# Top-2 routing pipeline: expert-rank PSUM placement and its synchronisation, spread of the row scatters over four steps, and step-loop bounds

A Trainium2 kernel in raw Bass, reviewed for correctness before it was run.

## The reference

~~~python
import numpy as np
import jax
import jax.numpy as jnp
def _softmax(x, axis=-1):
    return jax.nn.softmax(x, axis=axis)
def _gelu(x):
    return jax.nn.gelu(x, approximate=True)
def _silu(x):
    return jax.nn.silu(x)
def _sigmoid(x):
    return jax.nn.sigmoid(x)
def _layernorm(x, axis=-1, eps=1e-05):
    m = jnp.mean(x, axis=axis, keepdims=True)
    v = jnp.var(x, axis=axis, keepdims=True)
    return (x - m) / jnp.sqrt(v + eps)
def _scatter_add(tgt, idx, src, axis=0):
    return tgt.at[idx].add(src)
def _segment_sum(src, seg, n):
    return jax.ops.segment_sum(src, seg, n)
kernel_name = 'mk_adj_ffn_d1_adj_r2_cf4da2'
def setup_inputs(seed: int=0):
    np.random.seed(seed)
    _w = jnp.asarray
    def _rec_inputs():
        import jax
        import jax.numpy as jnp
        _gk = jax.random.key(seed)
        x = -0.000929 + 1 * jax.random.normal(jax.random.fold_in(_gk, 1), (64, 128, 128), jnp.float32)
        _w = (1.0 + jnp.arange(128, dtype=jnp.float32)) ** (-0.5)
        _w = _w / _w.mean()
        _pij = jnp.clip(0.125 * _w[:, None] * _w[None, :], 0.0, 1.0)
        _a = jax.random.uniform(jax.random.fold_in(_gk, 2), (64, 128, 128)) < _pij
        _a = jnp.logical_or(_a, jnp.eye(128, dtype=bool))
        _af = _a.astype(jnp.float32)
        adj = _af
        return (x, adj)
    x, adj = _rec_inputs()
    def _L0_gnn_setup():
        import jax, jax.numpy as jnp
        import numpy as np
        B, N = (1, 2048)
        D_IN, D_OUT, H = (128, 128, 8)
        HD = D_OUT // H
        NEG = -9000000000000000.0
        def _xavier(key, shape):
            lim = np.sqrt(6.0 / (shape[0] + shape[1])).astype(np.float32)
            return jax.random.uniform(key, shape, jnp.float32, -lim, lim)
        key = jax.random.key(seed)
        ks = jax.random.split(key, 8)
        x = jax.random.normal(ks[0], (B, N, D_IN), jnp.float32)
        adj = (jax.random.uniform(ks[1], (B, N, N)) < 0.05).astype(jnp.float32)
        idx = jnp.arange(N)
        adj = adj.at[:, idx, idx].set(1.0)
        Wq = _xavier(ks[2], (D_IN, D_OUT))
        bq = jnp.zeros((D_OUT,), jnp.float32)
        Wk = _xavier(ks[3], (D_IN, D_OUT))
        bk = jnp.zeros((D_OUT,), jnp.float32)
        Wv = _xavier(ks[4], (D_IN, D_OUT))
        bv = jnp.zeros((D_OUT,), jnp.float32)
        Wo = _xavier(ks[5], (D_OUT, D_OUT))
        bo = jnp.zeros((D_OUT,), jnp.float32)
        return dict(x=x, adj=adj, Wq=Wq, bq=bq, Wk=Wk, bk=bk, Wv=Wv, bv=bv, Wo=Wo, bo=bo)
    _L0_gnn_all = _L0_gnn_setup()
    _L0_gnn_in = {k: v for k, v in _L0_gnn_all.items() if k in ('Wq', 'bq', 'Wk', 'bk', 'Wv', 'bv', 'Wo', 'bo')}
    del _L0_gnn_all
    def _L0_ffn_setup():
        import jax, jax.numpy as jnp
        import numpy as np
        D_MODEL = 128
        N_EXPERTS = 16
        HIDDEN = 256
        SCALE = 0.02
        key = jax.random.key(seed)
        ks = jax.random.split(key, 5)
        x = jax.random.normal(ks[0], (4, 4096, D_MODEL), dtype=jnp.float32)
        gate_w = jax.random.normal(ks[1], (D_MODEL, N_EXPERTS), dtype=jnp.float32) * SCALE
        gate_b = jnp.zeros((N_EXPERTS,), dtype=jnp.float32)
        w1 = jax.random.normal(ks[2], (N_EXPERTS, D_MODEL, HIDDEN), dtype=jnp.float32) * SCALE
        w2 = jax.random.normal(ks[3], (N_EXPERTS, D_MODEL, HIDDEN), dtype=jnp.float32) * SCALE
        w3 = jax.random.normal(ks[4], (N_EXPERTS, HIDDEN, D_MODEL), dtype=jnp.float32) * SCALE
        return {'x': x, 'gate_w': gate_w, 'gate_b': gate_b, 'w1': w1, 'w2': w2, 'w3': w3}
    _L0_ffn_all = _L0_ffn_setup()
    _L0_ffn_in = {k: v for k, v in _L0_ffn_all.items() if k in ('gate_w', 'gate_b', 'w1', 'w2', 'w3')}
    del _L0_ffn_all
    return {'x': x, 'adj': adj, 'L0_gnn_Wq': _L0_gnn_in['Wq'], 'L0_gnn_bq': _L0_gnn_in['bq'], 'L0_gnn_Wk': _L0_gnn_in['Wk'], 'L0_gnn_bk': _L0_gnn_in['bk'], 'L0_gnn_Wv': _L0_gnn_in['Wv'], 'L0_gnn_bv': _L0_gnn_in['bv'], 'L0_gnn_Wo': _L0_gnn_in['Wo'], 'L0_gnn_bo': _L0_gnn_in['bo'], 'L0_ffn_gate_w': _L0_ffn_in['gate_w'], 'L0_ffn_gate_b': _L0_ffn_in['gate_b'], 'L0_ffn_w1': _L0_ffn_in['w1'], 'L0_ffn_w2': _L0_ffn_in['w2'], 'L0_ffn_w3': _L0_ffn_in['w3']}
def reference(x, adj, L0_gnn_Wq, L0_gnn_bq, L0_gnn_Wk, L0_gnn_bk, L0_gnn_Wv, L0_gnn_bv, L0_gnn_Wo, L0_gnn_bo, L0_ffn_gate_w, L0_ffn_gate_b, L0_ffn_w1, L0_ffn_w2, L0_ffn_w3):
    import jax
    import jax.numpy as jnp
    def _L0_gnn_ref(x, adj, Wq, bq, Wk, bk, Wv, bv, Wo, bo):
        import jax, jax.numpy as jnp
        import numpy as np
        B, N = (1, 2048)
        D_IN, D_OUT, H = (128, 128, 8)
        HD = D_OUT // H
        NEG = -9000000000000000.0
        def _xavier(key, shape):
            lim = np.sqrt(6.0 / (shape[0] + shape[1])).astype(np.float32)
            return jax.random.uniform(key, shape, jnp.float32, -lim, lim)
        b, n, _ = x.shape
        def split_heads(t):
            return t.reshape(b, n, H, HD).transpose(0, 2, 1, 3)
        q = split_heads(x @ Wq + bq)
        k = split_heads(x @ Wk + bk)
        v = split_heads(x @ Wv + bv)
        scores = jnp.einsum('bhqd,bhkd->bhqk', q, k) / np.float32(np.sqrt(HD))
        scores = jnp.where(adj[:, None, :, :] > 0, scores, jnp.float32(NEG))
        attn = jax.nn.softmax(scores, axis=-1)
        out = jnp.einsum('bhqk,bhkd->bhqd', attn, v)
        out = out.transpose(0, 2, 1, 3).reshape(b, n, D_OUT)
        return out @ Wo + bo
    def _L0_ffn_ref(x, gate_w, gate_b, w1, w2, w3):
        import jax, jax.numpy as jnp
        import numpy as np
        D_MODEL = 128
        N_EXPERTS = 16
        HIDDEN = 256
        SCALE = 0.02
        n_experts = w1.shape[0]
        logits = jnp.einsum('bsd,de->bse', x, gate_w) + gate_b
        probs = jax.nn.softmax(logits, axis=-1)
        top_probs, top_idx = jax.lax.top_k(probs, 2)
        top_probs = top_probs / jnp.sum(top_probs, axis=-1, keepdims=True)
        dispatch = jnp.sum(jax.nn.one_hot(top_idx, n_experts, dtype=x.dtype) * top_probs[..., None], axis=-2)
        h1 = jnp.einsum('bsd,edh->bseh', x, w1)
        h2 = jnp.einsum('bsd,edh->bseh', x, w2)
        hidden = jax.nn.silu(h1) * h2
        expert_out = jnp.einsum('bseh,eho->bseo', hidden, w3)
        return jnp.einsum('bseo,bse->bso', expert_out, dispatch)
    x = x + _L0_gnn_ref(_layernorm(x, axis=-1), adj, L0_gnn_Wq, L0_gnn_bq, L0_gnn_Wk, L0_gnn_bk, L0_gnn_Wv, L0_gnn_bv, L0_gnn_Wo, L0_gnn_bo)
    x = x + _L0_ffn_ref(_layernorm(x, axis=-1), L0_ffn_gate_w, L0_ffn_gate_b, L0_ffn_w1, L0_ffn_w2, L0_ffn_w3)
    return x
_drawn_inputs = setup_inputs
def setup_inputs(seed=0):
    import zlib
    import numpy as np
    out = dict(_drawn_inputs(seed))
    spreads = {'L0_gnn_bq': (0.0, 0.295),
     'L0_gnn_bk': (0.0, 0.8),
     'L0_gnn_bv': (0.0, 0.1),
     'L0_gnn_bo': (0.0, 0.1),
     'L0_ffn_gate_b': (0.0, 0.8)}
    factors = {'L0_ffn_gate_w': 8.0, 'L0_ffn_w1': 8.0, 'L0_ffn_w2': 8.0, 'L0_ffn_w3': 8.0}
    for name, (base, spread) in spreads.items():
        noise = np.random.default_rng([zlib.crc32(name.encode()), seed]).standard_normal(out[name].shape)
        drawn = base * np.exp(spread * noise) if base else spread * noise
        out[name] = jnp.asarray(drawn.astype(out[name].dtype))
    for name, factor in factors.items():
        out[name] = (out[name] * factor).astype(out[name].dtype)
    return out
~~~

## The kernel before

This version passed the check below.

Parts that the change does not touch are left out, as marked.

~~~python
from contextlib import ExitStack
import concourse.bass as bass
from concourse import mybir
F32 = mybir.dt.float32
F32R = mybir.dt.float32r
BF16 = mybir.dt.bfloat16
I32 = mybir.dt.int32
U32 = mybir.dt.uint32
ALU = mybir.AluOpType
ACT = mybir.ActivationFunctionType
AX = mybir.AxisListType
P = 128
EPS = 1e-5
NEG = -9000000000000000.0
QUAD = 4
def static(v):
    return isinstance(v, int)
def wait(eng, sem, count):
    if not static(count) or count > 0:
        eng.wait_ge(sem, count)
def graph_attention_moe(nc, x, adj, wq, bq, wk, bk, wv, bv, wo, bo, gate_w, gate_b, w1, w2, w3, out):
    G, N, D = x.shape
    E, _, HID = w1.shape
    HEADS = 8
    HD = D // HEADS
    assert N == P and D == P and HID == 2 * P and HD == 16 and G % QUAD == 0
    QSCALE = float(HD) ** -0.5
    TOKENS = G * N
    TOPK = 2
    REGION = TOKENS + P
    ROW = D + 2
    NT_MAX = TOPK * TOKENS // P + E - 1
    RING = 16
    NT = -(-NT_MAX // RING) * RING
    FILL_ROW = E * REGION
    UP, DOWN = 2 * HID, 2 * D
    CHUNK = 4
    PAIRS = 8
    LAG = 4
    TILE_LOOP = RING + LAG
    NCHUNK = G // CHUNK
    X_FIRST = min(3 * CHUNK, G)
    STATS, APPLY, XT, QKV = 5, 4, 3, 2
    T_FIRST = -STATS
    T_LOOP = 14
    T_LOOP_END = T_LOOP + (G - STATS - T_LOOP) // QUAD * QUAD
    T_LAST = G - QUAD + 13
    assert T_LOOP_END > T_LOOP
    PIECE = E * UP // 64
    SPLIT_FIRST = X_FIRST - 2
    SPLIT_STEPS = T_LOOP_END - SPLIT_FIRST + (E * UP - (T_LOOP_END - SPLIT_FIRST) * PIECE) // (2 * PIECE)
    assert E * UP == G * N and UP == 2 * DOWN and SPLIT_FIRST < T_LOOP and SPLIT_FIRST + SPLIT_STEPS < T_LAST
    assert (T_LOOP_END - SPLIT_FIRST) % 2 == 0
    xs = nc.dram_tensor("slots", (E * REGION + P, ROW), F32, kind="Internal").ap()
    ys = nc.dram_tensor("expert_rows", (TOPK * TOKENS, D), F32, kind="Internal").ap()
    with ExitStack() as ctx:
        def sb(name, shape, dt=F32):
            return ctx.enter_context(nc.sbuf_tensor(name, shape, dt))
        def sem(name):
            return ctx.enter_context(nc.semaphore(name))
        bank = [ctx.enter_context(nc.psum_tensor(f"bank{i}", [P, 512], F32)) for i in range(8)]
        score_bank, pt_bank, misc_bank = bank[0:4], bank[4:6], bank[6:8]
        with ExitStack() as first_use:
            adj_all = first_use.enter_context(nc.sbuf_tensor("adj_all", [P, G * N], F32))
            w12_sb = first_use.enter_context(nc.sbuf_tensor("w12_sb", [P, E * UP], F32))
# ... lines 66 to 73 left out
        ident, neg_ident = sb("ident", [P, P]), sb("neg_ident", [P, P], BF16)
        before_bf, ones_bf = sb("before_bf", [P, P], BF16), sb("ones_bf", [P, P], BF16)
        head_of, parity = sb("head_of", [P, HEADS]), sb("parity", [P, 2])
        bk_parity, bq_scaled = sb("bk_parity", [P, 2]), sb("bq_scaled", [P, 1])
# ... lines 78 to 90 left out
        top_f = sb("top_f", [P, QUAD * TOPK])
        onehot, chosen = sb("onehot", [P, QUAD, TOPK, E]), sb("chosen", [P, QUAD, E], BF16)
        gap, gap_exp, gap_den = sb("gap", [P, QUAD]), sb("gap_exp", [P, QUAD]), sb("gap_den", [P, QUAD])
        gates = sb("gates", [P, QUAD, TOPK])
# ... lines 95 to 117 left out
        s = {n: sem(n) for n in (
# ... lines 119 to 125 left out
            "x2T_psum", "x2T_done", "logit_psum", "logit_done",
            "top_val_done", "top_idx_done", "top_f_done", "onehot_done", "chosen_done", "gap_done", "gap_exp_done",
            "rank_psum", "place_done", "free_done", "place_hot_done", "slot_done", "gap_den_done", "gate1_done",
            "gates_done", "rows_made", "row_data", "dest_done",
            "counts_done", "free_i_done", "counts_psum", "nt_a", "nt_i", "nt_f", "upto_psum", "upto_done", "jump_done",
# ... lines 131 to 139 left out
        def wait_apart(eng, semaphore, count):
            if static(count) and count <= 0:
                return
            eng.wait_ge(semaphore, count)
# ... lines 144 to 148 left out
        def live(g):
            return not static(g) or 0 <= g < G
        def upto(count, most=G):
            return min(count, most) if static(count) else count
        def run_steps(eng, step):
            for t in range(T_FIRST, T_LOOP):
                step(t, t % QUAD)
            with eng.Fori(T_LOOP, T_LOOP_END - QUAD + 1, QUAD) as t:
                for k in range(QUAD):
                    step(t + k, (T_LOOP + k) % QUAD)
            for t in range(T_LOOP_END, T_LAST + 1):
                step(t, t % QUAD)
        def run_tiles(eng, tile_step):
            first, last = -2, NT + 3
            start = TILE_LOOP
            end = start + (NT - 2 - start) // RING * RING
            for t in range(first, start):
                tile_step(t, t % RING)
            with eng.Fori(start, end - RING + 1, RING) as t:
                for k in range(RING):
                    tile_step(t + k, (start + k) % RING)
            for t in range(end, last):
                tile_step(t, t % RING)
        def piece_of(t):
            i = t - SPLIT_FIRST
            if not static(i):
                return bass.ds(i * PIECE, PIECE)
            late = max(t - T_LOOP_END, 0)
            first = (i + late) * PIECE
            return slice(first, first + (2 if t >= T_LOOP_END else 1) * PIECE) if 0 <= i < SPLIT_STEPS else None
        SCATTER_STEPS = {3: (11, (0,)), 0: (12, (1,)), 1: (13, (2, 3)), 2: (0, ())}
        def quad_of(t, offset):
            if static(t):
                q = (t - offset) // QUAD
                return q if 0 <= q < G // QUAD else None
            return t
        def quad_count(t, offset, each=1):
            if static(t):
                return each * ((t - offset) // QUAD + 1)
            return (t - (offset - QUAD)) * each // QUAD if each % QUAD else (t - (offset - QUAD)) * (each // QUAD)
        block = ctx.enter_context(nc.Block())
        @block.sync
        def _(sp):
            x_v = x.rearrange("g n d -> n g d")
            adj_v = adj.rearrange("g n m -> n g m")
            xa = x_all[:, :].rearrange("p (g d) -> p g d", d=D)
            aa = adj_all[:, :].rearrange("p (g d) -> p g d", d=N)
            sp.dma_start(xa[:, 0:X_FIRST, :], x_v[:, 0:X_FIRST, :]).then_inc(s["x_first_loaded"], 16)
            for dst, src in ((wq_sb, wq), (wk_sb, wk), (wv_sb, wv), (wo_sb, wo), (gw_sb, gate_w)):
# ... lines 198 to 225 left out
            def load_tile(t, u, first_lap):
                if not first_lap:
                    wait_apart(sp, tile_scattered[u], t - u)
                row = sp.value_load(row_at[0:1, bass.ds(t, 1)], min_val=0, max_val=FILL_ROW)
# ... lines 230 to 248 left out
        def _(pool):
# ... lines 250 to 263 left out
            g_.iota(tile_iota[:, :], [[1, NT]], base=0, channel_multiplier=0, allow_small_or_imprecise_dtypes=True)
            g_.iota(tile_row0[:, :], [[P, NT]], base=0, channel_multiplier=0, allow_small_or_imprecise_dtypes=True)
            g_.iota(dest[:, :, :], [[TOPK * P, QUAD], [1, TOPK]], base=0, channel_multiplier=TOPK,
                    allow_small_or_imprecise_dtypes=True).then_inc(s["const_zeroed"], 1)
            pool.wait_ge(s["const_zeroed"], 1)
            g_.affine_select(out=ident[:, :], in_=ident[:, :], compare_op=ALU.not_equal, fill=1.0, base=0,
                             pattern=[[-1, P]], channel_multiplier=1)
            g_.affine_select(out=before_bf[:, :], in_=before_bf[:, :], compare_op=ALU.is_gt, fill=0.0, base=0,
                             pattern=[[1, P]], channel_multiplier=-1)
            g_.affine_select(out=upto16[:, :], in_=upto16[:, :], compare_op=ALU.is_ge, fill=0.0, base=0,
# ... lines 274 to 282 left out
            def step(t, k):
                if live(t + STATS) or live(t - 2):
                    b = (k + 1) % 2
                    if live(t + STATS):
# ... lines 287 to 295 left out
                if live(g):
                    pool.wait_ge(s["xn_done"], g + 1)
                    g_.tensor_tensor(cols(x_all, g), cols(x_all, g), bo_bc[:, :], ALU.add).then_inc(s["x_bo_done"], 1)
                offset, us = SCATTER_STEPS[k]
                if k in (3, 1) and quad_of(t, offset) is not None:
                    q, half = quad_count(t, offset), slice(0, 2) if k == 3 else slice(2, 4)
                    made = (t - 9) // 2
                    if k == 3:
                        pool.wait_ge(s["gates_done"], q)
                        pool.wait_ge(s["slot_done"], q)
                        wait_apart(pool, s["dest_done"], quad_count(t, offset + QUAD))
                    for u in range(half.start, half.stop):
                        wait_apart(pool, scattered[u], quad_count(t, offset + QUAD, 16 * TOPK))
                    g_.tensor_copy(rows[:, half, :, D], gates[:, half, :])
                    g_.tensor_copy(rows[:, half, :, D + 1].bitcast(I32), dest[:, half, :])
                    g_.tensor_copy(slot_out[:, half, :], slot[:, half, :]).then_inc(s["rows_made"], 1)
                    wait_apart(pool, s["rows_made"], made)
                    if k == 1:
                        g_.tensor_scalar(dest[:, :, :], dest[:, :, :], float(QUAD * P * TOPK), None, ALU.add
                                         ).then_inc(s["dest_done"], 1)
                if us and quad_of(t, offset) is not None:
                    for u in us:
                        g = t - offset + u if static(t) else t + (u - offset)
                        wait_apart(pool, s["row_data"], g + 1)
                        for c in range(TOPK):
                            g_.indirect_dma_start(
                                out=xs, out_offset=bass.IndirectOffsetOnAxis(ap=slot_out[:, u, c:c + 1], axis=0),
                                in_=rows[:, u, c, :], in_offset=None,
                                bounds_check=FILL_ROW - 1, oob_is_err=False).then_inc(scattered[u], 16)
            run_steps(pool, step)
            def scatter_tile(t, u):
                wait_apart(pool, s["tile_out_done"], t + 1)
                g_.indirect_dma_start(
                    out=ys, out_offset=bass.IndirectOffsetOnAxis(ap=tile_in[:, u, D + 1:D + 2].bitcast(I32), axis=0),
                    in_=tile_out[:, u, :], in_offset=None,
                    bounds_check=TOPK * TOKENS - 1, oob_is_err=False).then_inc(tile_scattered[u], 16)
            with pool.Fori(0, NT - RING + 1, RING) as t:
                for u in range(RING):
                    scatter_tile(t + u, u)
        @block.vector
        def _(dve):
# ... lines 337 to 350 left out
            dve.wait_ge(s["x_first_loaded"], 16)
            def mark_absent(first, last):
                v.tensor_scalar(no_edge[:, first * N:last * N], adj_all[:, first * N:last * N], 0.0, None, ALU.is_le
                                ).then_inc(s["mask_done"], 1)
            def route_top2(t, k):
# ... lines 356 to 359 left out
                if k == 3:
                    if quad_of(t, 11) is not None:
                        dve.wait_ge(s["gap_exp_done"], quad_count(t, 11))
                    v.tensor_tensor(gap[:, :], top_val[:, :, 1], top_val[:, :, 0], ALU.subtract
                                    ).then_inc(s["gap_done"], 1)
            def route_onehot(t):
                dve.wait_ge(s["top_idx_done"], t - 4)
                v.tensor_copy(top_f[:, :].rearrange("p (u c) -> p u c", c=TOPK), top_idx[:, :, 0:TOPK]
                              ).then_inc(s["top_f_done"], 1)
                dve.wait_ge(s["top_f_done"], quad_count(t, 8))
                v.tensor_tensor(onehot[:, :, :, :].rearrange("p u c e -> p (u c) e"),
                                expert_iota[:, :].unsqueeze(1).to_broadcast([P, QUAD * TOPK, E]),
                                top_f[:, :].unsqueeze(2).to_broadcast([P, QUAD * TOPK, E]), ALU.is_equal
                                ).then_inc(s["onehot_done"], 1)
                dve.wait_ge(s["onehot_done"], quad_count(t, 8))
                v.tensor_tensor(chosen[:, :, :], onehot[:, :, 0, :], onehot[:, :, 1, :], ALU.add
                                ).then_inc(s["chosen_done"], 1)
            def route_places(t, misc):
                q = quad_count(t, 10)
                rank = misc[:, 256:256 + (QUAD + 1) * E].rearrange("p (u e) -> p u e", e=E)
                dve.wait_ge(s["rank_psum"], q)
                wait(dve, s["free_done"], quad_count(t, 10 + QUAD))
                v.tensor_tensor(place[:, :, :], rank[:, 0:QUAD, :],
                                next_free[:, :].unsqueeze(1).to_broadcast([P, QUAD, E]), ALU.add
                                ).then_inc(s["place_done"], 1)
                dve.wait_ge(s["place_done"], q)
                v.tensor_tensor(next_free[:, :], rank[:, QUAD, :], next_free[:, :], ALU.add).then_inc(s["free_done"], 1)
            def route_slots(t):
                q = quad_count(t, 10)
# ... lines 389 to 391 left out
                dve.wait_ge(s["place_hot_done"], q)
                wait(dve, s["rows_made"], quad_count(t, 10 + QUAD, 2))
                with nc.allow_low_precision(reason="whole numbers below 2^24, exact in float32 and int32"):
                    v.tensor_reduce(slot[:, :, :].rearrange("p u c -> p (u c)"),
                                    place_hot[:, :, :, :].rearrange("p u c e -> p (u c) e"), AX.X, ALU.add
                                    ).then_inc(s["slot_done"], 1)
            def route_gates(t):
                q = quad_count(t, 9)
                wait(dve, s["rows_made"], quad_count(t, 9 + QUAD, 2))
                dve.wait_ge(s["gap_exp_done"], q)
                v.tensor_scalar(gap_den[:, :], gap_exp[:, :], 1.0, None, ALU.add).then_inc(s["gap_den_done"], 1)
# ... lines 403 to 411 left out
            def step(t, k):
# ... lines 413 to 421 left out
                def row_max(h):
                    dve.wait_ge(s["score_psum"], 2 * t + h + 1)
                    v.tensor_reduce(neg_max[:, k % 2, 4 * h:4 * h + 4],
                                    score_bank[2 * (k % 2) + h][:, :].rearrange("p (a n) -> p a n", a=4),
                                    AX.X, ALU.max, negate=True).then_inc(s["max_done"], 1)
                if live(t):
                    row_max(0)
# ... lines 429 to 437 left out
                if live(g):
                    dve.wait_ge(s["pt_psum"], 2 * g + 1)
                    wait(dve, s["pv_psum"], 2 * (g - 1) + 1)
                    v.tensor_copy(probsT[:, 0:4, :], pt_bank[0][:, :].rearrange("p (h n) -> p h n", h=4)
                                  ).then_inc(s["pt0_done"], 1)
# ... lines 443 to 450 left out
                if live(g):
                    dve.wait_ge(s["wo_psum"], g + 1)
                    dve.wait_ge(s["x_bo_done"], g + 1)
                    v.tensor_tensor(cols(x_all, g), m0[:, 0:D], cols(x_all, g), ALU.add).then_inc(s["x2_done"], 1)
                g = t + STATS
                if live(g):
                    b = (k + STATS) % 2
                    v.bn_stats(stats[:, 0, :], cols(x_all, g)).then_inc(s["stats1_done"], 1)
                if live(t - 2):
                    wait_apart(dve, s["x2_done"], t - 1)
                    v.bn_stats(stats[:, 1, :], cols(x_all, t - 2)).then_inc(s["stats2_done"], 1)
                if live(g):
                    wait_apart(dve, s["stats1_done"], g + 1)
                    v.bn_aggr(mean_var[:, b, 0, :], stats[:, 0, :]).then_inc(s["mv1_done"], 1)
                g = t - 2
                if live(g):
                    wait_apart(dve, s["stats2_done"], g + 1)
                    v.bn_aggr(mean_var[:, (k + 1) % 2, 1, :], stats[:, 1, :]).then_inc(s["mv2_done"], 1)
                if live(t):
                    row_max(1)
                g = t - 4
                if live(g):
                    dve.wait_ge(s["logit_psum"], g + 1)
                    wait(dve, s["x2T_psum"], upto(t - 2))
                    if k == 2 and quad_of(t, 10) is not None:
                        dve.wait_ge(s["rank_psum"], quad_count(t, 10))
                    v.tensor_tensor(logits[:, k, :], m1[:, P:P + E], gb_bc[:, :], ALU.add).then_inc(s["logit_done"], 1)
                g = t - 3
                if live(g):
                    dve.wait_ge(s["x2T_psum"], g + 1)
                    v.tensor_copy(x2T[:, :], m1[:, 0:P]).then_inc(s["x2T_done"], 1)
                if k == 2 and quad_of(t, 10) is not None:
                    route_places(t, m1)
                g = t - 1
                if live(g):
                    o_ps = m0[:, 0:HEADS * (HD + 1)].rearrange("p (h d) -> p h d", h=HEADS)
                    dve.wait_ge(s["pv_psum"], 2 * g + 2)
                    v.reciprocal(recip_sum[:, :], o_ps[:, :, HD]).then_inc(s["recip_done"], 1)
                    dve.wait_ge(s["recip_done"], g + 1)
                    wait(dve, s["oT_psum"], g)
                    v.tensor_tensor(o_norm[:, :].rearrange("p (h d) -> p h d", h=HEADS), o_ps[:, :, 0:HD],
                                    recip_sum[:, :].unsqueeze(2).to_broadcast([P, HEADS, HD]), ALU.mult
                                    ).then_inc(s["o_done"], 1)
                g = t - 2
                if live(g):
                    b = (k + 1) % 2
                    dve.wait_ge(s["rstd_done"], t - T_FIRST + 1)
                    wait(dve, s["x2T_psum"], g - 3)
                    wait(dve, s["x2n_kept"], g - 3)
                    v.tensor_scalar(x2n[:, (k + 2) % 4, :], cols(x_all, g), mean_var[:, b, 1, 0:1], rstd[:, b, 1:2],
                                    ALU.subtract, ALU.mult).then_inc(s["x2n_done"], 1)
                if piece_of(t - 1) is not None:
                    split_lo(t - 1)
                if k == 0 and quad_of(t, 8) is not None:
                    route_onehot(t)
                if live(t - 4):
                    route_top2(t, k)
                if k == 1 and quad_of(t, 9) is not None:
                    route_gates(t)
                if k == 2 and quad_of(t, 10) is not None:
                    route_slots(t)
            run_steps(dve, step)
            dve.wait_ge(s["free_done"], G // QUAD)
            v.tensor_copy(next_free_i[:, :], next_free[:, :]).then_inc(s["free_i_done"], 1)
            v.tensor_tensor(counts[:, :], next_free[:, :], region_base[:, :], ALU.subtract).then_inc(s["counts_done"], 1)
# ... lines 516 to 536 left out
            def tile_step(t, k):
# ... lines 538 to 550 left out
                g = t - 1
                if not static(g) or 0 <= g < NT:
                    b = (k + 1) % 2
                    dve.wait_ge(s["hT_psum"], g + 1)
# ... lines 555 to 565 left out
        def _(act):
            a = nc.scalar
            act.wait_ge(s["const_dve"], 1)
            def step(t, k):
                m0, m1 = misc_bank[k % 2], misc_bank[(k + 1) % 2]
                def exps(h):
                    act.wait_ge(s["max_done"], 2 * t + h + 1)
# ... lines 573 to 579 left out
                if live(g):
                    act.wait_ge(s["oT_psum"], g + 1)
                    a.copy(o_T[:, :], m1[:, 0:P]).then_inc(s["oT_done"], 1)
                if live(t):
                    exps(0)
                g = t - 1
                if live(g):
                    act.wait_ge(s["pt_psum"], 2 * g + 2)
                    wait(act, s["pv_psum"], 2 * (g - 1) + 2)
                    a.copy(probsT[:, 4:8, :], pt_bank[1][:, :].rearrange("p (h n) -> p h n", h=4)
                           ).then_inc(s["pt1_done"], 1)
                g = t + XT
                if live(g):
                    act.wait_ge(s["xT_psum"], g + 1)
                    wait(act, s["qkv_psum"], g - 1)
                    a.copy(xnT[:, (k + XT) % 2, :], m1[:, 0:P]).then_inc(s["xnT_done"], 1)
                if live(t):
                    exps(1)
                g = t - 3
                if live(g):
                    act.wait_ge(s["x2n_done"], g + 1)
                    a.copy(kept_at(g), x2n[:, (k + 1) % 4, :]).then_inc(s["x2n_kept"], 1)
                offset, us = SCATTER_STEPS[k]
                if us and quad_of(t, offset) is not None:
                    for u in us:
                        g = t - offset + u if static(t) else t + (u - offset)
                        act.wait_ge(s["x2n_kept"], g + 1)
                        if not static(g) or g >= QUAD:
                            act.wait_ge(scattered[u], quad_count(t, offset + QUAD, 16 * TOPK))
                        a.copy(rows[:, u, :, 0:D], kept_at(g).unsqueeze(1).to_broadcast([P, TOPK, D])
                               ).then_inc(s["row_data"], 1)
                if k == 1 and quad_of(t, 9) is not None:
                    q = quad_count(t, 9)
                    act.wait_ge(s["gap_done"], q)
                    wait(act, s["gates_done"], quad_count(t, 9 + QUAD))
                    a.activation(gap_exp[:, :], gap[:, :], ACT.Exp).then_inc(s["gap_exp_done"], 1)
                piece = piece_of(t)
                if piece is not None:
                    if static(t) and t == SPLIT_FIRST:
                        act.wait_ge(s["experts_loaded"], 16 * 4)
                        act.wait_ge(s["mask_done"], 2)
                    a.copy(w12_hi[:, piece], w12_sb[:, piece]).then_inc(s["w12_hi_done"], 1)
                g = t + QKV
                if live(g):
# ... lines 624 to 626 left out
                    for par in range(2):
                        a.activation(k_parity[:, b, par, :], m1[:, P:2 * P], ACT.Identity,
                                     bias=bk_parity[:, par:par + 1], scale=parity[:, par:par + 1])
                    a.activation(qT[:, b, :], m1[:, 0:P], ACT.Identity, bias=bq_scaled[:, :], scale=QSCALE)
                    wait(act, s["pv_psum"], 2 * (g - 4) + 2)
                    a.copy(v_aug[:, (k + QKV) % 4, :, 0:HD], m1[:, 2 * P:3 * P].rearrange("p (h d) -> p h d", h=HEADS)
                           ).then_inc(s["qkv_done"], 1)
            run_steps(act, step)
            def tile_step(t, k):
                g = t + 1
                if not static(g) or 0 <= g < NT:
                    b = (k + 1) % 2
                    act.wait_ge(s["tile_T_psum"], g + 1)
                    wait(act, s["gemm1_psum"], g - 1)
                    a.copy(tile_T_hi[:, b, :], bank[6 + b][:, 0:P]).then_inc(s["tile_T_hi_done"], 1)
                if not static(t) or 0 <= t < NT:
                    b = k % 2
                    act.wait_ge(s["gemm1_psum"], t + 1)
                    wait(act, s["hidden_done"], t - 1)
                    a.activation(silu[:, b, :], bank[b][:, 0:HID], ACT.Silu).then_inc(s["silu_done"], 1)
                g = t - 3
                if not static(g) or 0 <= g < NT:
                    u = (k - 3) % RING
                    act.wait_ge(s["gemm2_psum"], g + 1)
                    if not static(g) or g >= RING:
                        act.wait_ge(tile_scattered[u], g - u)
                    a.activation(tile_out[:, u, :], bank[4 + (k + 1) % 2][:, 0:D], ACT.Copy,
# ... lines 654 to 658 left out
        def _(pe):
            mm, tr = nc.tensor.matmul, nc.tensor.transpose
            pe.wait_ge(s["const_dve"], 1)
            mm(misc_bank[0][:, 0:D], bv_cols[:, :], wo_sb[:, :], start=True, stop=True).then_inc(s["bias_psum"], 1)
            pe.wait_ge(s["bias_done"], 1)
            def step(t, k):
                m0, m1 = misc_bank[k % 2], misc_bank[(k + 1) % 2]
                def scores(h):
# ... lines 667 to 670 left out
                    for j in range(2):
                        last = mm(at[:, 2 * j * P:2 * (j + 1) * P], q_pairs[:, k % 2, 2 * h + j, :],
                                  k_parity[:, k % 2, :, :].rearrange("p a n -> p (a n)"), start=False, stop=(j == 1))
                    last.then_inc(s["score_psum"], 1)
                def transpose_probs(h):
                    g = t - 1
                    pe.wait_ge(s["exp_done"], 2 * g + h + 1)
                    wait(pe, s["pt1_done" if h else "pt0_done"], g)
                    for i in range(4):
                        last = tr(pt_bank[h][:, i * P:(i + 1) * P], probs[:, (k + 1) % 2, 4 * h + i, :], ident[:, :])
                    last.then_inc(s["pt_psum"], 1)
                def weigh_values(h):
                    g = t - 1
                    pe.wait_ge(s["pt1_done" if h else "pt0_done"], g + 1)
                    for head in range(4 * h, 4 * h + 4):
                        last = mm(m0[:, head * (HD + 1):(head + 1) * (HD + 1)], probsT[:, head, :],
                                  v_aug[:, (k + 3) % 4, head, :], start=True, stop=True)
                    last.then_inc(s["pv_psum"], 1)
                if live(t):
                    pe.wait_ge(s["q_spread"], t + 1)
# ... lines 691 to 694 left out
                if live(g):
                    pe.wait_ge(s["o_done"], g + 1)
                    tr(m1[:, 0:P], o_norm[:, :], ident[:, :]).then_inc(s["oT_psum"], 1)
                if live(t - 1):
                    transpose_probs(0)
                if live(g):
                    pe.wait_ge(s["oT_done"], g + 1)
                    pe.wait_ge(s["qkv_done"], upto(t + 2))
                    if static(t):
                        wait(pe, s["x2T_done"], upto(t - 3))
                        wait(pe, s["logit_done"], upto(t - 4))
                        wait(pe, s["free_done"], upto((t - 11) // QUAD + 1, G // QUAD))
                    mm(m0[:, 0:D], o_T[:, :], wo_sb[:, :], start=True, stop=True).then_inc(s["wo_psum"], 1)
                if live(t - 1):
                    transpose_probs(1)
                g = t + XT
                if live(g):
                    pe.wait_ge(s["xn_done"], g + 1)
                    wait(pe, s["oT_done"], t - 1)
                    if static(t):
                        wait(pe, s["qkv_done"], t + 1)
                    tr(m1[:, 0:P], xn[:, (k + XT) % 2, :], ident[:, :]).then_inc(s["xT_psum"], 1)
                if live(t):
                    scores(1)
                if live(t - 1):
                    wait(pe, s["x2_done"], t - 1)
                    pe.wait_ge(s["qkv_done"], upto(t + 2))
                    weigh_values(0)
                if live(t - 4) or live(t - 3) or (k == 2 and quad_of(t, 10) is not None):
                    pe.wait_ge(s["xnT_done"], upto(t + XT + 1))
                    if static(t):
                        wait(pe, s["oT_done"], upto(t - 1))
                        wait(pe, s["x2_done"], upto(t - 2))
                        wait(pe, s["logit_done"], upto(t - 5))
                        wait(pe, s["x2T_done"], upto(t - 4))
                if live(t - 4):
                    pe.wait_ge(s["x2T_done"], t - 3)
                    mm(m1[:, P:P + E], x2T[:, :], gw_sb[:, :], start=True, stop=True).then_inc(s["logit_psum"], 1)
                if k == 2 and quad_of(t, 10) is not None:
                    pe.wait_ge(s["chosen_done"], quad_count(t, 10))
                    for u in range(QUAD + 1):
                        at = m1[:, 256 + u * E:256 + (u + 1) * E]
                        if u < QUAD:
                            last = mm(at, before_bf[:, :], chosen[:, u, :], start=True, stop=(u == 0))
                        for w in range(u):
                            last = mm(at, ones_bf[:, :], chosen[:, w, :], start=(u == QUAD and w == 0), stop=(w == u - 1))
                    last.then_inc(s["rank_psum"], 1)
                g = t - 3
                if live(g):
                    pe.wait_ge(s["x2n_done"], g + 1)
                    tr(m1[:, 0:P], x2n[:, (k + 1) % 4, :], ident[:, :]).then_inc(s["x2T_psum"], 1)
                if live(t - 1):
                    weigh_values(1)
                g = t + QKV
                if live(g):
                    b = (k + QKV) % 2
                    pe.wait_ge(s["xnT_done"], upto(g + 2))
                    wait(pe, s["x2T_done"], t - 2)
                    wait(pe, s["logit_done"], t - 3)
                    if k == 2 and quad_of(t, 10) is not None:
                        pe.wait_ge(s["free_done"], quad_count(t, 10))
                    mm(m1[:, 0:P], wq_sb[:, :], xnT[:, b, :], start=True, stop=True)
                    mm(m1[:, P:2 * P], wk_sb[:, :], xnT[:, b, :], start=True, stop=True)
                    mm(m1[:, 2 * P:3 * P], xnT[:, b, :], wv_sb[:, :], start=True, stop=True).then_inc(s["qkv_psum"], 1)
            run_steps(pe, step)
            pe.wait_ge(s["counts_done"], 1)
            mm(misc_bank[0][0:E, 0:1], counts[0:1, :], one[0:1, :], start=True, stop=True).then_inc(s["counts_psum"], 1)
            pe.wait_ge(s["nt_f"], 1)
            mm(misc_bank[1][0:E, 0:1], upto16[:, :], ntiles[:, :], start=True, stop=True).then_inc(s["upto_psum"], 1)
            pe.wait_ge(s["passed_done"], 1)
            pe.wait_ge(s["jump_done"], 1)
            mm(misc_bank[0][0:1, 0:NT], one[0:E, :], passed[:, :], start=True, stop=True)
            mm(misc_bank[1][0:1, 0:NT], jump[:, :], passed[:, :], start=True, stop=True).then_inc(s["table_psum"], 1)
            pe.wait_ge(s["table_done"], 2)
            pe.wait_ge(s["experts_loaded"], 16 * 4)
            column_regs = [pe.alloc_register(f"columns{i}") for i in range(LAG + RING)]
            def load_columns(t):
                count = min(LAG + RING, NT - (t - LAG)) if static(t) else LAG + RING
                at = slice(t - LAG, t - LAG + count) if static(t) else bass.ds(t - LAG, count)
                pe.load(column_regs[0:count], w_at[0:1, at])
            def columns(i):
                return pe.snap(column_regs[i], min_val=0, max_val=(E - 1) * DOWN)
            def due(g):
                return not static(g) or 0 <= g < NT
            pe.wait_ge(s["w12_lo_done"], SPLIT_STEPS)
            def tile_step(t, k):
                i = (k - TILE_LOOP) % RING + LAG
                if static(t) and t < TILE_LOOP:
                    i = t
                    if t == 0:
# ... lines 785 to 787 left out
                if due(t):
# ... lines 789 to 791 left out
                    wait(pe, s["hidden_done"], t - 1)
                    mm(bank[b][:, :], tile_T_hi[:, b, :], w12_hi[:, bass.ds(2 * col, UP)],
                       start=True, stop=False)
                    mm(bank[b][:, :], tile_T_hi[:, b, :], w12_lo[:, bass.ds(2 * col, UP)],
                       start=False, stop=False)
                    pe.wait_ge(s["tile_T_lo_done"], t + 1)
                    mm(bank[b][:, :], tile_T_lo[:, b, :], w12_hi[:, bass.ds(2 * col, UP)],
                       start=False, stop=True).then_inc(s["gemm1_psum"], 1)
                g = t - 3
                if due(g):
# ... lines 802 to 804 left out
                    for c in range(2):
                        last = mm(bank[4 + b][:, 0:D], hiddenT[:, b, c * P:(c + 1) * P],
                                  w3_sb[:, bass.ds(col + c * D, D)], start=(c == 0), stop=(c == 1))
                    last.then_inc(s["gemm2_psum"], 1)
                g = t + 2
                if due(g):
# ... lines 811 to 815 left out
                if due(g):
# ... lines 817 to 819 left out
                    for c in range(2):
                        last = tr(bank[2 + b][:, c * P:(c + 1) * P], hidden[:, b, c * P:(c + 1) * P], ident[:, :])
                    last.then_inc(s["hT_psum"], 1)
            run_tiles(pe, tile_step)
_INS = ["x", "adj", "L0_gnn_Wq", "L0_gnn_bq", "L0_gnn_Wk", "L0_gnn_bk", "L0_gnn_Wv", "L0_gnn_bv", "L0_gnn_Wo",
        "L0_gnn_bo", "L0_ffn_gate_w", "L0_ffn_gate_b", "L0_ffn_w1", "L0_ffn_w2", "L0_ffn_w3"]
def kernel(**inputs):
# ... lines 827 to 831 left out
    for name in _INS:
        a = np.ascontiguousarray(inputs[name])
        arrays[f"in_{name}"] = a
        args.append(nc.dram_tensor(f"in_{name}", a.shape, mybir.dt.from_np(a.dtype), kind="ExternalInput").ap())
    out = nc.dram_tensor("out", arrays["in_x"].shape, F32, kind="ExternalOutput").ap()
# ... lines 837 to 840 left out
~~~

## The change

The change moves the once-per-quad rank matmuls out of the bank shared with logits, x2T and QKV and into the bank that holds the attention output. The logits and QKV paths then no longer stall on `rank_psum` and `free_done`. One `pv_psum` wait, placed ahead of `route_places`, serves both the rank reads and the normalisation. The fourth group's row copy and scatter get their own step at offset 14, so each step scatters one group, and `T_LOOP` and `T_LAST` are shifted to match.

~~~diff
--- before.py
+++ after.py
@@ -41,11 +41,11 @@
     NCHUNK = G // CHUNK
     X_FIRST = min(3 * CHUNK, G)
     STATS, APPLY, XT, QKV = 5, 4, 3, 2
     T_FIRST = -STATS
-    T_LOOP = 14
+    T_LOOP = 18
     T_LOOP_END = T_LOOP + (G - STATS - T_LOOP) // QUAD * QUAD
-    T_LAST = G - QUAD + 13
+    T_LAST = G - QUAD + 14
     assert T_LOOP_END > T_LOOP
     PIECE = E * UP // 64
     SPLIT_FIRST = X_FIRST - 2
     SPLIT_STEPS = T_LOOP_END - SPLIT_FIRST + (E * UP - (T_LOOP_END - SPLIT_FIRST) * PIECE) // (2 * PIECE)
@@ -175,9 +175,9 @@
                 return bass.ds(i * PIECE, PIECE)
             late = max(t - T_LOOP_END, 0)
             first = (i + late) * PIECE
             return slice(first, first + (2 if t >= T_LOOP_END else 1) * PIECE) if 0 <= i < SPLIT_STEPS else None
-        SCATTER_STEPS = {3: (11, (0,)), 0: (12, (1,)), 1: (13, (2, 3)), 2: (0, ())}
+        SCATTER_STEPS = {3: (11, (0,)), 0: (12, (1,)), 1: (13, (2,)), 2: (14, (3,))}
         def quad_of(t, offset):
             if static(t):
                 q = (t - offset) // QUAD
                 return q if 0 <= q < G // QUAD else None
@@ -312,9 +312,9 @@
                     wait_apart(pool, s["rows_made"], made)
                     if k == 1:
                         g_.tensor_scalar(dest[:, :, :], dest[:, :, :], float(QUAD * P * TOPK), None, ALU.add
                                          ).then_inc(s["dest_done"], 1)
-                if us and quad_of(t, offset) is not None:
+                if quad_of(t, offset) is not None:
                     for u in us:
                         g = t - offset + u if static(t) else t + (u - offset)
                         wait_apart(pool, s["row_data"], g + 1)
                         for c in range(TOPK):
@@ -471,21 +471,20 @@
                 g = t - 4
                 if live(g):
                     dve.wait_ge(s["logit_psum"], g + 1)
                     wait(dve, s["x2T_psum"], upto(t - 2))
-                    if k == 2 and quad_of(t, 10) is not None:
-                        dve.wait_ge(s["rank_psum"], quad_count(t, 10))
                     v.tensor_tensor(logits[:, k, :], m1[:, P:P + E], gb_bc[:, :], ALU.add).then_inc(s["logit_done"], 1)
                 g = t - 3
                 if live(g):
                     dve.wait_ge(s["x2T_psum"], g + 1)
                     v.tensor_copy(x2T[:, :], m1[:, 0:P]).then_inc(s["x2T_done"], 1)
+                if live(t - 1):
+                    dve.wait_ge(s["pv_psum"], 2 * t)
                 if k == 2 and quad_of(t, 10) is not None:
-                    route_places(t, m1)
+                    route_places(t, m0)
                 g = t - 1
                 if live(g):
                     o_ps = m0[:, 0:HEADS * (HD + 1)].rearrange("p (h d) -> p h d", h=HEADS)
-                    dve.wait_ge(s["pv_psum"], 2 * g + 2)
                     v.reciprocal(recip_sum[:, :], o_ps[:, :, HD]).then_inc(s["recip_done"], 1)
                     dve.wait_ge(s["recip_done"], g + 1)
                     wait(dve, s["oT_psum"], g)
                     v.tensor_tensor(o_norm[:, :].rearrange("p (h d) -> p h d", h=HEADS), o_ps[:, :, 0:HD],
@@ -599,9 +598,9 @@
                 if live(g):
                     act.wait_ge(s["x2n_done"], g + 1)
                     a.copy(kept_at(g), x2n[:, (k + 1) % 4, :]).then_inc(s["x2n_kept"], 1)
                 offset, us = SCATTER_STEPS[k]
-                if us and quad_of(t, offset) is not None:
+                if quad_of(t, offset) is not None:
                     for u in us:
                         g = t - offset + u if static(t) else t + (u - offset)
                         act.wait_ge(s["x2n_kept"], g + 1)
                         if not static(g) or g >= QUAD:
@@ -719,9 +718,19 @@
                 if live(t - 1):
                     wait(pe, s["x2_done"], t - 1)
                     pe.wait_ge(s["qkv_done"], upto(t + 2))
                     weigh_values(0)
-                if live(t - 4) or live(t - 3) or (k == 2 and quad_of(t, 10) is not None):
+                if k == 2 and quad_of(t, 10) is not None:
+                    pe.wait_ge(s["chosen_done"], quad_count(t, 10))
+                    pe.wait_ge(s["x2_done"], upto(t - 1))
+                    for u in range(QUAD + 1):
+                        at = m0[:, 256 + u * E:256 + (u + 1) * E]
+                        if u < QUAD:
+                            last = mm(at, before_bf[:, :], chosen[:, u, :], start=True, stop=(u == 0))
+                        for w in range(u):
+                            last = mm(at, ones_bf[:, :], chosen[:, w, :], start=(u == QUAD and w == 0), stop=(w == u - 1))
+                    last.then_inc(s["rank_psum"], 1)
+                if live(t - 4) or live(t - 3):
                     pe.wait_ge(s["xnT_done"], upto(t + XT + 1))
                     if static(t):
                         wait(pe, s["oT_done"], upto(t - 1))
                         wait(pe, s["x2_done"], upto(t - 2))
@@ -729,17 +738,8 @@
                         wait(pe, s["x2T_done"], upto(t - 4))
                 if live(t - 4):
                     pe.wait_ge(s["x2T_done"], t - 3)
                     mm(m1[:, P:P + E], x2T[:, :], gw_sb[:, :], start=True, stop=True).then_inc(s["logit_psum"], 1)
-                if k == 2 and quad_of(t, 10) is not None:
-                    pe.wait_ge(s["chosen_done"], quad_count(t, 10))
-                    for u in range(QUAD + 1):
-                        at = m1[:, 256 + u * E:256 + (u + 1) * E]
-                        if u < QUAD:
-                            last = mm(at, before_bf[:, :], chosen[:, u, :], start=True, stop=(u == 0))
-                        for w in range(u):
-                            last = mm(at, ones_bf[:, :], chosen[:, w, :], start=(u == QUAD and w == 0), stop=(w == u - 1))
-                    last.then_inc(s["rank_psum"], 1)
                 g = t - 3
                 if live(g):
                     pe.wait_ge(s["x2n_done"], g + 1)
                     tr(m1[:, 0:P], x2n[:, (k + 1) % 4, :], ident[:, :]).then_inc(s["x2T_psum"], 1)
@@ -750,10 +750,8 @@
                     b = (k + QKV) % 2
                     pe.wait_ge(s["xnT_done"], upto(g + 2))
                     wait(pe, s["x2T_done"], t - 2)
                     wait(pe, s["logit_done"], t - 3)
-                    if k == 2 and quad_of(t, 10) is not None:
-                        pe.wait_ge(s["free_done"], quad_count(t, 10))
                     mm(m1[:, 0:P], wq_sb[:, :], xnT[:, b, :], start=True, stop=True)
                     mm(m1[:, P:2 * P], wk_sb[:, :], xnT[:, b, :], start=True, stop=True)
                     mm(m1[:, 2 * P:3 * P], xnT[:, b, :], wv_sb[:, :], start=True, stop=True).then_inc(s["qkv_psum"], 1)
             run_steps(pe, step)
~~~

## The check

The check is the build for the chip, then a run in the instruction-level simulator with its race detector on. The run must end, and the outputs must be finite and agree with the reference within bounds. The ways it can end:

A. it passes
B. a data race: two accesses to the same memory (SBUF, PSUM or DRAM) that nothing orders, a PSUM bank conflict among them
C. a semaphore race: a wait that different increments can meet, or an increment or clear that is not ordered with a wait and can change what the wait sees
D. deadlock or hang: instructions wait on each other for ever, whether the build finds the cycle, the simulator stops, or the run times out
E. NaN or inf turns up in an output or on the way
F. wrong values: finite, but they differ from the reference by more than the check allows
G. a read of memory that was never written or still holds another tile's data, or an access out of bounds
H. the build refuses the kernel: no space, an operand or instruction that the hardware rules do not allow, or a check of the builder such as low-precision accumulation
I. the chip stops the program with an error

## The review, before the run

**Bounds.** G=64 gives `T_LOOP=18`, `T_LOOP_END=18+40=58` (as before) and `T_LAST=74`. `SPLIT_STEPS` stays 56, and 10+56=66 < 74. The loop still enters at k=2. Offset 14 is 2 mod 4. The last scatter is t=74, quad 15, g=63. Safe.

**Scatter of u=3.**
- ACT writes `rows[:,3]` at g+11, the same delay as the other groups, so `kept_at` is held no longer than for them.
- At t=18 ACT waits `scattered[3]` ≥ (18-14)*8 = 32, which pool's two DMAs at t=14 supply.
- Pool fills the tail columns and `slot_out` at t=13 and waits `rows_made`. It rewrites them at t=17 only after `scattered[3]` ≥ 32.
- `row_data` still counts g+1 in order. Safe.

**Columns and accumulation.** Rank uses m0[256:336] and pv uses m0[0:136]. Each rank group opens and closes before the next starts, and the pv matmuls are single-shot, so cleared written-bits do no harm. Numerics are unchanged.

**Deadlock.** DVE's `dve.wait_ge(s["pv_psum"], 2 * t)` now follows the x2T copy. PE reaches `weigh_values(1)` using only DVE results from step t-1 or from earlier in step t. QKV's `x2T_done` wait is satisfied before DVE blocks. No cycle.

**Bank order, steady state (k=2, bank `misc_bank[0]`).**
- Step t-1's logits and x2T reads of this bank precede `o_done` t-1 on DVE. PE waits for that before oT, hence before rank.
- ACT's QKV reads are covered by `qkv_done`, and the x2 read by `x2_done`.
- `route_places` follows pv. The next write to this bank is oT at t+1, which waits for an `o_done` issued after `route_places`.

This chain closes, but it runs entirely through attention work guarded by `live(t - 2)` and `live(t - 1)`.

**Bank order, drain.** Rank also runs at t=66 (quad 14) and t=70 (quad 15), where neither guard holds.

At t=65 k=1, so m1 is `misc_bank[0]`. PE puts logits g=61 and the x2T transpose g=62 there. DVE step 65 reads both, after its x2 add and the bn work.

At t=66 PE skips oT, wo and `weigh_values`. Its first work is rank into m0 = `misc_bank[0]`, behind only two waits:
- `chosen_done` ≥ 15, signalled in DVE step 64.
- `x2_done` ≥ upto(65) = 64, signalled in DVE step 65 before the logits add and the x2T copy.

Nothing makes PE wait for `logit_done` 62 or `x2T_done` 63. The drained static waits (`logit_done`, `x2T_done`) and `pe.wait_ge(s["x2T_done"], t - 3)` now come after rank. PE therefore writes columns 256:336 while DVE reads columns 0:144 of the same bank and partitions.

The other side is open too. At t=67 m1 is `misc_bank[0]`, and the logit matmul for g=63 waits `x2T_done` ≥ 64. DVE signals that in step 66 just before `route_places`, whose two adds read rank from `misc_bank[0]`. The only remaining PE wait on `free_done` sits inside the wo block, which is not live at 67. The logit write and the rank reads are unordered.

The old placement was safe here. Rank at 66 used `misc_bank[1]`, behind the static waits and `x2T_done` 63, and step 67's logits went to the other bank.

The columns are disjoint, so values might survive in a byte-level model. The Trainium skill's PSUM page says a TensorE write and a VectorE access to one bank and quadrant collide even at disjoint columns. The kernel's own waits, such as `x2T_psum` before the logits read, keep banks apart in the same way.

t=70 is fine: `chosen_done` 16 comes from DVE step 68, after the last logits read in step 67, and no later step writes this bank before `counts_done`.

**Least trusted place:** the rank block's waits on PE at t=66, and the logit matmul at t=67.

Chances: A 10%, B 83%, C 1%, D 2%, E 0.5%, F 1.5%, G 1%, H 0.5%, I 0.5%.

Forecast: B.

## The result

The version failed with a data race.

~~~text
PsumBankConflict: PSUM bank conflict (core 0): DVE READ(bank6) and the earlier PE WRITE(bank6) both use PSUM bank 6, partitions 0-31, and nothing orders them: the earlier instruction is PE instruction #2128 and engine DVE is only synchronized with PE instructions through #2114. Two engines may not access one 2048-byte PSUM bank within the same 32-partition quadrant at the same time, reads included and whether or not their bytes overlap (here partitions 0-127 on PE and 0-127 on DVE): the bank is one single-ported RAM per partition and the hardware does not arbitrate. On trn2 the NEFF runs to completion and NRT reports TRAINIUM_NC_ERROR_TYPE_PSUM_COLLISION (NRT_EXEC_COMPLETED_WITH_ERR, code 1004), a colliding read can return corrupted data and a colliding Activation or DVE write is mostly dropped; measured for every pairing of a PE write, an Activation read or write and a DVE read or write in one block, clean across quadrants and across banks. Order the two with a semaphore wait, or put them on different banks. (neuron-cc's scheduler fences such pairs, in a pass concourse does not run; Tile serializes the accesses to each PSUM bank.)
Prior Instruction I-7405 :  PE Matmult out=[dt.float32@bank6_set+320:[[512, 128], [1, 16]]] in=[dt.bfloat16@chosen_set+48:[[64, 128], [1, 16]], dt.bfloat16@ones_bf_set:[[128, 128], [1, 128]]] start_tensor_calc=False stop_tensor_calc=True tile_size=(128, 128) tile_position=(0, 0)  update:S[rank_psum]++1
Current Instruction I-3403 : DVE TensorTensor wait:S[x2T_psum]>=63 out=[dt.float32@logits_set+16:[[64, 128], [1, 16]]] in=[dt.float32@bank6_set+128:[[512, 128], [1, 16]], dt.float32@gb_bc_set:[[16, 128], [1, 16]]] op=AluOpType.add  update:S[logit_done]++1
~~~

## The repair

A later version passed the same check. Against the failing version:

~~~diff
--- before.py
+++ after.py
@@ -716,32 +716,36 @@
                 if live(t):
                     scores(1)
                 if live(t - 1):
                     wait(pe, s["x2_done"], t - 1)
                     pe.wait_ge(s["qkv_done"], upto(t + 2))
                     weigh_values(0)
                 if k == 2 and quad_of(t, 10) is not None:
                     pe.wait_ge(s["chosen_done"], quad_count(t, 10))
                     pe.wait_ge(s["x2_done"], upto(t - 1))
+                    if static(t):
+                        pe.wait_ge(s["logit_done"], upto(t - 4))
+                        pe.wait_ge(s["x2T_done"], upto(t - 3))
                     for u in range(QUAD + 1):
                         at = m0[:, 256 + u * E:256 + (u + 1) * E]
                         if u < QUAD:
                             last = mm(at, before_bf[:, :], chosen[:, u, :], start=True, stop=(u == 0))
                         for w in range(u):
                             last = mm(at, ones_bf[:, :], chosen[:, w, :], start=(u == QUAD and w == 0), stop=(w == u - 1))
                     last.then_inc(s["rank_psum"], 1)
                 if live(t - 4) or live(t - 3):
                     pe.wait_ge(s["xnT_done"], upto(t + XT + 1))
                     if static(t):
                         wait(pe, s["oT_done"], upto(t - 1))
                         wait(pe, s["x2_done"], upto(t - 2))
                         wait(pe, s["logit_done"], upto(t - 5))
                         wait(pe, s["x2T_done"], upto(t - 4))
+                        wait(pe, s["free_done"], upto((t - 11) // QUAD + 1, G // QUAD))
                 if live(t - 4):
                     pe.wait_ge(s["x2T_done"], t - 3)
                     mm(m1[:, P:P + E], x2T[:, :], gw_sb[:, :], start=True, stop=True).then_inc(s["logit_psum"], 1)
                 g = t - 3
                 if live(g):
                     pe.wait_ge(s["x2n_done"], g + 1)
                     tr(m1[:, 0:P], x2n[:, (k + 1) % 4, :], ident[:, :]).then_inc(s["x2T_psum"], 1)
                 if live(t - 1):
                     weigh_values(1)
~~~

## Which parts matter

Each of these was run through the same check:

- only the part of the repair at lines 725 to 725 (from `for u in range(QUAD + 1):`) of the failing version: failed with a data race ("PsumBankConflict: PSUM bank conflict (core 0): PE WRITE(bank6) and the earlier DVE READ(bank6) both use PSUM bank 6, partitions 0-31, and nothing orders them: the earlier instruction is DVE instruction #1516 and engine PE is only synchronized with DVE instructions through #1515. Two engines may not access one 2048-byte PSUM bank within the same 32-partition quadrant at the same time, reads included and whether or not their bytes overlap (here partitions 0-127 on DVE and 0-127 on PE): the bank is one single-ported RAM per partition and the hardware does n")
- only the part of the repair at lines 739 to 739 (from `if live(t - 4):`) of the failing version: failed with a data race, as before

## Why

**Which instructions collide.** The PE instruction writes `bank6_set+320`, 16 columns wide, from `ones_bf_set` and `chosen_set+48`. Offset 320 is 256 + 4·16 and `chosen` offset 48 is group 3, so this is the last matmul of a rank block (u=4, w=3). The DVE instruction reads `bank6_set+128` and writes `logits_set+16`. That is the logits add with k=1, and its wait `x2T_psum >= 63` is `upto(t - 2)` with t=65. Bank 6 is `misc_bank[0]`.

**Order of events.** At t=65, m1 is `misc_bank[0]`. PE puts the logits of g=61 and the transpose of g=62 there, and DVE step 65 reads both. At t=66 PE skips everything guarded by `live(t - 1)` or by the drained attention group, so its first work is the rank block, now in m0, again `misc_bank[0]`. Two waits guard it:
- `chosen_done` ≥ 15, raised in DVE step 64.
- `pe.wait_ge(s["x2_done"], upto(t - 1))`, which is 64. DVE raises it in step 65, ahead of the logits add and the x2T copy.

In steady state the same count t-1 is raised in DVE step t, so it covers the reads of step t-1. The cap at G removes that margin at t=66, where the uncapped count would be 65 and never arrives. `o_done`, the other ordering, is gone because no oT transpose is left.

The tool's numbers fit this. DVE is ordered with PE through #2114, which fits the g=62 transpose that `x2T_psum` 63 stands for. The rank block has 1+2+3+4+4 = 14 matmuls, and 2114 + 14 = 2128, the named instruction.

**A second race in the other direction.** At t=67, m1 is `misc_bank[0]` again and the logit matmul for g=63 writes it. Its `x2T_done` ≥ 64 is raised in DVE step 66, just before `route_places` reads the rank from that bank. The existing `free_done` wait sits inside the wo block, which is not live at t=67. The run with only the first part of the repair shows a race of this shape: an earlier DVE read #1516, with PE synchronised through #1515. That fits the x2T copy and the `place` add right after it. The printed message is cut before it names the PE instruction, so placing it at t=67 rests on the code.

**The repair.** Both parts are needed, as each alone still fails.
- The waits before the rank loop come to `logit_done` ≥ 62 and `x2T_done` ≥ 63 at t=66, exactly the two reads of DVE step 65.
- The `free_done` wait under `live(t - 4) or live(t - 3)` comes to (67-11)//4+1 = 15 at t=67. The second add of `route_places` raises that count, so both rank reads are over.

These are real ordering edges, so they cure the fault. They apply only to static steps; the `Fori` body is left as it was and passes.

**What has no part in it.** The new `SCATTER_STEPS`, `T_LOOP`, `T_LAST`, the `if us and` edits and the moved `pv_psum` wait stand unchanged in the passing version.

**Not settled.** Whether `x2T_done` alone would do in the first part was not run; DVE raises it after the logits add. The run with only the second part is reported just as a data race "as before", without its text.

## On a chip

It could do harm on a chip: the Trainium skill's PSUM page says a TensorE write and a VectorE access to one bank and quadrant at the same time raise `PSUM_COLLISION` even at disjoint columns, and colliding reads mostly return wrong data. Here the logits or the x2T of late graphs, or the rank of a late quad, would be at risk. Whether the accesses would meet in time is not shown; the code only leaves them free to.

## The review in hindsight

The forecast was right, and so was the place. The deciding step was to follow the rank block past the last live attention work instead of stopping at the steady-state chain: at t=66 "Its first work is rank into m0 = `misc_bank[0]`, behind only two waits", with the DVE step that raises each of them worked out. The missing waits it named, "`logit_done` 62 or `x2T_done` 63", are the values the repair uses at that step. It also found the second race at t=67 through `free_done`, which the run with only the first part of the repair bears out.

The steady-state account is right but leaves out a second cover. It credits the ordering to `o_done` and uses `x2_done` only for the x2 read. In steady state `x2_done` ≥ t-1 is raised in DVE step t and by itself covers step t-1's reads. At t=66 that cover is gone: no count of 65 is ever raised, and the `upto` cap lets PE go on at 64.

## What to carry to other kernels

When work is moved to another PSUM bank, list every reader and writer of the new bank and check the order per bank, not per column: the checker and the Trainium skill's PSUM page both treat disjoint columns of one bank and quadrant as a conflict. Then redo the check in the drain steps, where guards such as `live(...)` remove the instructions that carried the ordering and a capped count such as `upto(t - 1)` can be met one or more steps earlier. Check both directions, the new write against older reads and the new reads against the next write. Here each direction lacked its own wait, and fixing only one still failed.
